# A change to a kernel

A Trainium2 kernel in raw Bass. Each change is traced through the code before it is run; then its result is given, and at the end why.

## The kernel

This version passes the check below. Parts that the changes do not touch are left out, as marked.

~~~python
from contextlib import ExitStack
import numpy as np
import concourse.bass as bass
from concourse import mybir
F32 = mybir.dt.float32
BF16 = mybir.dt.bfloat16
U16 = mybir.dt.uint16
U8 = mybir.dt.uint8
F16 = mybir.dt.float16
ACT = mybir.ActivationFunctionType
ALU = mybir.AluOpType
AX = mybir.AxisListType
P = 128
D = 256
DC = D // P
H = 16
HD = D // H
BANK = 512
# ... lines 19 to 22 left out
def build(nc, a, out):
    NT = a["x"].shape[0] * a["x"].shape[1]
    NK = a["ctx_T"].shape[1]
    QT, KT = NT // P, NK // P
    UNITS = H * QT
# ... lines 28 to 32 left out
    TG = 4
    NG = QT // TG
    x_t = a["x"].rearrange("b t d -> (b t) d").rearrange("(n p) d -> p n d", p=P)
# ... lines 36 to 39 left out
    att_d = nc.dram_tensor("attention_outputs", [NG, P, TG, D], F32, kind="Internal").ap()
    top = ExitStack()
    with top:
        def sb(name, shape, dt, ctx=top):
            return ctx.enter_context(nc.sbuf_tensor(name, shape, dt))
        def ps(name, shape, dt, ctx):
            per_bank = BANK * 4 // mybir.dt.size(dt)
            used = int(np.prod(shape[1:]))
            whole = ctx.enter_context(nc.psum_tensor(name, [P, -(-used // per_bank) * per_bank], dt))
            names = [f"d{i}" for i in range(len(shape) - 1)]
            return whole[:, 0:used].rearrange(f"p ({' '.join(names)}) -> p {' '.join(names)}",
                                              **dict(zip(names, shape[1:])))
        def sem(name, ctx=top):
            return ctx.enter_context(nc.semaphore(name))
        x_all = sb("x_all", [P, QT, D], F32)
        ident = sb("ident", [P, P], F32)
        ident_h = sb("ident_h", [P, P], BF16)
        ones = sb("ones", [P, P], F32)
        eps = sb("eps", [P, 1], F32)
        mean_var = sb("mean_var", [P, QT, 2], F32)
        rstd = sb("rstd", [P, QT], F32)
# ... lines 61 to 66 stand in the diff
        pre = ExitStack()
        wkv_sb = sb("wkv_sb", [P, DC, 2 * D], F32, pre)
        b_all = sb("b_all", [P, 3 * D], F32, pre)
        b_parts = sb("b_parts", [P, 3 * D], BF16, pre)
        ones_h = sb("ones_h", [P, P], BF16, pre)
        v_amax = sb("v_amax", [P, D], F32, pre)
        wq_sb = sb("wq_sb", [P, DC, D], F32, pre)
        v_f = sb("v_f", [P, KT, D], F32, pre)
        s_wkv = sem("key_value_weights_loaded")
        s_bkv = sem("biases_loaded")
        s_wq = sem("query_weights_loaded")
        s_x = sem("x_loaded")
        s_zero = sem("constants_filled")
        s_id = sem("constants_ready")
        s_vd = sem("values_stored", mid)
        with nc.Block() as block:
            @block.sync
            def _(sp):
                def weights(dst, src, s):
                    sp.dma_start(dst[:], src.rearrange("(c p) n -> p c n", p=P)).then_inc(s, 16)
# ... lines 87 to 94 left out
            def _(pool):
                nc.gpsimd.memset(b_all[:], 0.0).then_inc(s_zero, 1)
                nc.gpsimd.memset(ident[:], 0.0).then_inc(s_zero, 1)
# ... lines 98 to 101 left out
                for m in (ident, ident_h):
# ... lines 103 to 144 left out
        def after(it):
            return it + START + 1
        def heads(ap):
            return ap.rearrange("p g (h d) -> p (g h) d", d=HD)
        def spread(ap):
            return ap.rearrange("p g h -> p (g h)").unsqueeze(2).to_broadcast([P, G * H, HD])
        def part(i, r):
            return k_parts[i][:, :, :, r, :].rearrange("p g h d -> p (g h) d")
        with nc.Block() as block:
            cT_d = a["ctx_T"].rearrange("(c p) n -> p c n", p=P)
            @block.sync
            def _(sp):
                def load(it, i):
                    sp.dma_start(cT[i][:], cT_d[:, :, bass.ds(it * G * P, G * P)]).then_inc(s_c[i], 16)
                load(0, 0)
                load(1, 1)
                sp.dma_start(x_all[:], x_t).then_inc(s_x, 16)
                for dst, src in ((wq_sb, a["L0_xattn_Wq"]), (wp_sb, a["L0_xattn_Wp"])):
                    sp.dma_start(dst[:], src.rearrange("(c p) n -> p c n", p=P)).then_inc(s_wq, 16)
                with sp.Fori(0, NI // 2 - 1) as k:
# ... lines 165 to 170 left out
            def _(pool):
                pool.sem_inc(s_kd, START)
                pool.sem_inc(s_kp, START)
                def first_remainder(it, i):
                    pool.wait_ge(s_k0, after(it))
                    pool.sem_inc(s_zero, 1)
                    nc.gpsimd.tensor_tensor(heads(k_b[i][:]), heads(k_a[i][:]), part(i, 0), ALU.subtract).then_inc(s_kd, 1)
                def second_remainder(it, i):
                    pool.wait_ge(s_k1, after(it))
                    pool.sem_inc(s_zero, 1)
                    nc.gpsimd.tensor_tensor(part(i, 2), heads(k_b[i][:]), part(i, 1), ALU.subtract).then_inc(s_kp, 1)
                def store(it, i):
                    pool.wait_ge(s_kts, after(it))
                    pool.dma_start(kT_d.rearrange("(c p) n -> p c n", p=P)[:, :, bass.ds(it * G * P, G * P)],
# ... lines 185 to 188 left out
                with pool.Fori(0, NI // 2 - 1) as k:
# ... lines 190 to 200 left out
            def _(pe):
                pe.sem_inc(s_kv, START)
                pe.sem_inc(s_ktp, START)
# ... lines 204 to 213 left out
                def turn(it, i):
                    pe.wait_ge(s_kp, after(it))
                    pe.wait_ge(s_kts, after(it - 2))
                    for g in range(G):
                        flat = k_parts[i][:, g].rearrange("p h r d -> p (h r d)")
                        for c in range(KC):
                            mm = nc.tensor.transpose(pKT[i][:, g, c * P:(c + 1) * P], flat[:, c * P:(c + 1) * P],
                                                     ident_h[:])
                    mm.then_inc(s_ktp, 1)
# ... lines 223 to 227 left out
                with pe.Fori(0, NI // 2 - 2) as k:
                    for i in range(2):
                        turn(k * 2 + i, i)
                        project(k * 2 + i + 3, k + 1 + i, 1 - i)
                turn(NI - 4, 0)
                project(NI - 1, NI // 2 - 1, 1)
                for it in range(NI - 3, NI):
                    turn(it, it % 2)
            @block.scalar
            def _(act):
                for s in (s_kc, s_vc, s_kts, s_k0, s_k1):
                    act.sem_inc(s, START)
                def copies(it, i):
# ... lines 241 to 243 left out
                    nc.scalar.copy(v_f[:, bass.ds(it * G, G), :], pKV[i][:, :, D:2 * D]).then_inc(s_vc, 1)
# ... lines 245 to 268 left out
                with act.Fori(1, NI // 2 - 2) as k:
# ... lines 270 to 286 left out
            def _(dve):
                dve.sem_inc(s_kq, START)
# ... lines 289 to 302 left out
                def quantise(it, i):
# ... lines 304 to 315 left out
                    link(nc.vector.tensor_scalar(k_r[:], k_s[:], ROUND, ROUND, ALU.add, ALU.subtract))
                    dve.wait_ge(s_kd, after(it - 2))
                    nc.vector.tensor_tensor(heads(k_a[i][:]), heads(k_r[:]), spread(k_st[:]), ALU.mult).then_inc(s_kq, 1)
                def statistics(t):
                    nc.vector.bn_stats(stats[:, bass.ds(t, 1), :].rearrange("p a n -> p (a n)"),
                                       x_all[:, bass.ds(t, 1), :].rearrange("p a n -> p (a n)")).then_inc(s_st, 1)
                def value_maximum(k):
                    dve.wait_ge(s_vc, after(2 * k + 1))
                    dve.wait_ge(s_vm, 2 * k + 1)
                    nc.vector.tensor_reduce(v_four[:], v_f[:, bass.ds(k * 2 * G, 2 * G), :].rearrange("p t c -> p c t"),
# ... lines 326 to 334 left out
                for i in range(2):
                    statistics(i)
                with dve.Fori(1, NI // 2) as k:
                    for i in range(2):
                        quantise(k * 2 + i, i)
                        statistics(k * 2 + i)
# ... lines 341 to 385 left out
        with nc.Block() as block:
            @block.gpsimd
            def _(pool):
                for it in range(NI_Q):
                    if it >= 2:
                        pool.wait_ge(s_xt, it - 1)
                    for g in range(G):
                        t = it * G + g
                        last = nc.gpsimd.tensor_scalar(xn[it % 2][:, g, :], x_all[:, t, :], mean_var[:, t, 0:1],
# ... lines 395 to 397 left out
            def _(pe):
                def project(it):
# ... lines 400 to 403 left out
                    for g in range(G):
                        for c in range(DC):
                            mm = nc.tensor.transpose(pX[i][:, g, c, :], xn[i][:, g, c * P:(c + 1) * P], ident[:])
# ... lines 407 to 418 left out
                def turn(it):
                    i = it % 2
                    pe.wait_ge(s_qi, it + 1)
                    if it >= 2:
                        pe.wait_ge(s_qts, it - 1)
                    for g in range(G):
                        for c in range(DC):
                            mm = nc.tensor.transpose(pQT[i][:, g, c, :], q_int[i][:, g, c * P:(c + 1) * P], ident_h[:])
                    mm.then_inc(s_qtp, 1)
                project(0)
                project(1)
                for it in range(NI_Q):
# ... lines 431 to 433 left out
                    if it >= 1:
                        turn(it - 1)
                    if it == V_FIRST:
                        for c in range(DC):
                            mm = nc.tensor.transpose(pV[:, c, :], v_amax[:, c * P:(c + 1) * P], ident[:])
# ... lines 439 to 445 left out
                turn(NI_Q - 1)
# ... lines 447 to 477 left out
            def _(dve):
# ... lines 479 to 483 left out
                def queries(it):
# ... lines 485 to 488 left out
                    link(nc.vector.tensor_scalar(q_step[:, 0:UNITS].rearrange("p (h t) -> p t h", h=H)
# ... lines 490 to 494 left out
                    nc.vector.tensor_scalar(q_int[i][:], q_a[:], ROUND, ROUND, ALU.add, ALU.subtract).then_inc(s_qi, 1)
                def value_steps():
# ... lines 497 to 502 left out
                    for c in range(DC):
                        nc.vector.tensor_scalar(v_diag[:, c, :], ident[:], v_step[:, c:c + 1], None,
                                                ALU.mult).then_inc(s_v, 1)
                        nc.vector.tensor_scalar(wps_sb[:, c, :], wp_sb[:, c, :], v_step[:, c:c + 1], None, ALU.mult)
                def round_values(b):
# ... lines 508 to 512 left out
                    nc.vector.tensor_tensor(part_v, part_v, v_rst[:].unsqueeze(1).to_broadcast([P, VB, D]),
                                            ALU.mult).then_inc(s_vi, 1)
                    dve.wait_ge(s_vi, b + 1)
                    nc.vector.tensor_scalar(v_int[:, :, b * VB:(b + 1) * VB, :].rearrange("p h k d -> p k h d"),
                                            part_v.rearrange("p k (h d) -> p k h d", d=HD), ROUND, ROUND, ALU.add,
# ... lines 518 to 540 left out
        k_area = x_all[:].rearrange("p t d -> p (t d)").bitcast(BF16)
# ... lines 542 to 549 left out
        WIDTH = ((4, 3, 4, 3, 2), (3, 4, 3, 4, 2))
        NM = len(WIDTH[0])
        RING = 2
        NE = 4
        EW = NK // NE
        EK = KT // NE
        EP = EK // 2
        PAIRS = KT // 2
        HEADS = NG * H
# ... lines 559 to 561 left out
        assert NM % RING == 1 and all(sum(w) * BANK == NK for w in WIDTH)
# ... lines 563 to 566 left out
        step = [sb(f"step{i}", [P, TG], F32, xs) for i in range(2)]
# ... lines 568 to 571 left out
        m_part = [sb(f"m_part{i}", [P, NM], F32, xs) for i in range(2)]
        m_rest = [sb(f"m_rest{i}", [P, NM], F32, xs) for i in range(2)]
# ... lines 574 to 592 left out
        s_mu = sem("scores_copied", xs)
# ... lines 594 to 603 left out
        s_as = sem("group_stored", xs)
        s_go = sem("transfer_may_begin", xs)
        s_turn = sem("values_may_be_staged", xs)
        def scored(u, j):
            return u * NM + j + 1
# ... lines 609 to 613 left out
        def slot(u, j):
            return ring[(u * NM + j) % RING]
# ... lines 616 to 620 left out
        def exists(u):
            return not isinstance(u, int) or 0 <= u < UNITS
        with nc.Block() as block:
            @block.sync
            def _(sp):
                def turn(u, t):
                    par = t % 2
                    for j in range(NE):
                        sp.wait_ge(s_eu, exped(u, j))
                        if exists(u - 2):
                            sp.sem_inc(s_go, 1)
                            sp.wait_ge(s_un, exped(u - 2, j))
                        sp.sem_inc(s_go, 1)
                        sp.dma_start(pairs[par][:, j * EP:(j + 1) * EP, :],
                                     n_op[par][:, j * EW:(j + 1) * EW].bitcast(U16),
# ... lines 636 to 644 stand in the diff
                    cols = bass.ds(g * TG * P, TG * P)
                    pool.dma_start(k_op[b][0:KR, :], kT_d[h * KR:(h + 1) * KR, :]).then_inc(s_k[b], 16)
                    for r in range(PARTS):
                        pool.dma_start(q_op[b][r * HD:(r + 1) * HD, :], qT_d[h * HD:(h + 1) * HD, cols]
                                       ).then_inc(s_qh[b], 16)
                def load_values(h, b):
                    pool.dma_start(v_st[b][:], v_d[h]).then_inc(s_v[b], 16)
                def stage_steps(g, h):
                    nc.gpsimd.tensor_copy(step[h % 2][:], q_step[:, bass.ds(g * TG + h * QT, TG)]).then_inc(s_st, 1)
                def stage_values(b):
                    nc.gpsimd.tensor_copy(v_op[b][:, :, 0:HD], v_st[b][:].rearrange("p (k d) -> p k d", d=HD)
                                          ).then_inc(s_vo, 1)
                def values(i, b, h, more):
                    pool.wait_ge(s_v[b], (i + 2 - b) * 8)
                    ge(pool, s_av, (i - 1) * TG)
                    pool.sem_inc(s_turn, 1)
                    stage_values(b)
                    if more:
                        pool.wait_ge(s_vo, i + 1)
                        pool.sem_inc(s_turn, 1)
                        load_values((h + 2) % H, b)
                def keys(g, h, i):
                    pool.wait_ge(s_mu, scored((i - 2) * TG + TG - 1, NM - 1))
                    stage_steps(g, h)
                    load_keys(g, h, h % 2)
                def store(g):
                    pool.wait_ge(s_fin, (g + 1) * H)
                    pool.sem_inc(s_turn, 1)
                    pool.dma_start(att_d[bass.ds(g, 1)].rearrange("a p t d -> (a p) t d"), att_g[:]).then_inc(s_as, 16)
                def unpack(u, t, j):
# ... lines 675 to 678 left out
                    pool.sem_inc(s_turn, 1)
                    src = pairs[par][:, j * EP:(j + 1) * EP, :].rearrange("p a b -> p (a b)").bitcast(U8).rearrange(
                        "p (a b c) -> p a c b", c=2, b=P)
                    nc.gpsimd.tensor_copy(nT[par][:, j * EK:(j + 1) * EK, :].rearrange("p (a c) b -> p a c b", c=2), src
                                          ).then_inc(s_un, 1)
                def head(g, h, i):
                    for t in range(TG):
# ... lines 686 to 694 left out
                        if t == 1 and (not isinstance(i, int) or 2 <= i + 1 < HEADS):
# ... lines 696 to 714 left out
                with pool.Fori(1, NG - 1) as g:
                    for h in range(H):
                        head(g, h, g * H + h)
                for h in range(H):
                    head(NG - 1, h, (NG - 1) * H + h)
                store(NG - 1)
                pool.wait_ge(s_as, 16 * NG)
            @block.tensor
            def _(pe):
                def scores(j, b, t):
                    at, width = span(t % 2, j)
                    if j == NM - 1 or j == NM - 3:
# ... lines 727 to 749 left out
                def period(i, hp, t):
                    u = i * TG + t
                    for x in PE_STEPS:
                        if x[0] in "MN":
                            j, ahead = int(x[1]), 1 if x[0] == "M" else 2
                            if exists(u + ahead):
# ... lines 756 to 759 left out
                                pe.wait_ge(s_mu, scored(u + ahead, j - RING))
# ... lines 761 to 772 left out
                for j in range(NM + 2):
                    if j >= RING:
                        pe.wait_ge(s_mu, j + 1 - RING)
                    scores(j % NM, 0, j // NM)
# ... lines 777 to 779 left out
                with pe.Fori(1, HEADS // 2 - 1) as pair:
# ... lines 781 to 783 left out
                for hp in range(2):
                    for t in range(TG):
                        period(HEADS - 2 + hp, hp, t)
                for t in range(TG - 2, TG):
                    for half in range(2):
                        value_product(UNITS - TG + t, HEADS - 1, 1, t, half)
                fold_groups(HEADS - 1)
            @block.vector
            def _(dve):
                def copy_scores(u, j, b, t):
                    at, width = span(t % 2, j)
                    first, last = at // EW, (at + width * BANK - 1) // EW
                    if j == 0 or first < last or at % EW == 0:
                        ge(dve, s_eu, exped(u - 2, last))
                    dve.wait_ge(s_m, scored(u, j))
                    nc.vector.tensor_scalar(score[t % 2][:, at:at + width * BANK], slot(t, j)[:, 0:width * BANK],
                                            step[b][:, t:t + 1], None, ALU.mult, ALU.min,
                                            accum_out=m_part[t % 2][:, j:j + 1]).then_inc(s_mu, 1)
                def make_bias(u, par):
                    dve.wait_ge(s_mu, scored(u, NM - 1))
                    nc.vector.tensor_scalar(m_rest[par][:], m_part[par][:], LN255, None, ALU.add, ALU.min,
# ... lines 805 to 825 left out
                for g in range(CG):
                    nc.vector.tensor_scalar(fold[32 * g:32 * g + 32, :], ident[32 * g:32 * g + 32, 32 * g:32 * g + HD],
                                            1.0, None, ALU.mult).then_inc(s_fold, 1)
                dve.wait_ge(s_st, 1)
                for j in range(NM):
# ... lines 831 to 834 left out
                with dve.Fori(1, NG - 1) as g:
# ... lines 836 to 838 left out
                for h in range(H):
                    for t in range(TG):
                        period(NG - 1, h, t)
                invert(HEADS - 1)
            @block.scalar
            def _(act):
# ... lines 845 to 862 left out
                def finish(i, g, h):
                    if h == 0:
                        ge(act, s_as, g * 16)
# ... lines 866 to 888 left out
                with act.Fori(1, NG) as g:
# ... lines 890 to 892 left out
                denominators(HEADS - 1, 1)
                copy_products(HEADS - 1)
                finish(HEADS - 1, NG - 1, H - 1)
        xs.close()
        def layer_norm(which, stats):
            with ExitStack() as ln:
                s_st = sem(f"statistics_{which}", ln)
                s_sd = sem(f"deviation_{which}", ln)
                with nc.Block() as block:
                    @block.vector
                    def _(dve):
                        for t in range(QT):
                            last = nc.vector.bn_aggr(mean_var[:, t, :], stats[:, t, :])
                        last.then_inc(s_st, 1)
                        dve.wait_ge(s_sd, 1)
                        nc.vector.reciprocal(rstd[:], std[:])
                    @block.scalar
                    def _(act):
# ... lines 911 to 949 stand in the diff
                    pe.wait_ge(s_r, after(t - 2))
                    for c in range(DC):
                        mm = nc.tensor.matmul(pY[i], aT[i][:, c, :], wps_sb[:, c, :], start=c == 0, stop=c == DC - 1)
                    mm.then_inc(s_y, 1)
                turn(0)
                for t in range(QT):
                    if t + 1 < QT:
                        turn(t + 1)
                    project(t, t % 2)
            @block.scalar
            def _(act):
                act.sem_inc(s_ac, START)
                with act.Fori(0, QT // 2) as k:
                    for i in range(2):
                        t = k * 2 + i
                        act.wait_ge(s_at, after(t))
                        act.wait_ge(s_y, after(t - 2))
                        nc.scalar.copy(aT[i][:], pA[i]).then_inc(s_ac, 1)
# ... lines 968 to 983 stand in the diff
        mid.close()
        B = 64
        NB = P // B
        KH = 4
        GH = H // KH
        KD = KH * HD
        QK = D + KD
        HC = P // HD
        RMS_EPS = 1e-6
        layer_norm("first", stats_ln)
        sa = ExitStack()
        wqkv_sb = sb("wqkv_sb", [P, DC, QK + KD], F32, sa)
        wo_sb = sb("wo_sb", [P, DC, D], F32, sa)
        rope = sb("rope", [P, 2, HD], F32, sa)
# ... lines 998 to 1026 left out
        with nc.Block() as block:
            @block.sync
            def _(sp):
                at = 0
                for src in (a["L0_attn_Wq"], a["L0_attn_Wk"], a["L0_attn_Wv"]):
                    n = src.shape[1]
                    sp.dma_start(wqkv_sb[:, :, at:at + n], src.rearrange("(c p) n -> p c n", p=P)).then_inc(s_sw, 16)
# ... lines 1034 to 1038 left out
            def _(pool):
                nc.gpsimd.memset(rms_eps[:], RMS_EPS).then_inc(s_ep, 1)
                for t in range(QT):
                    if t >= 2:
                        pool.wait_ge(s_yt, t - 1)
                    nc.gpsimd.tensor_scalar(y_n[t % 2][:], x_all[:, t, :], mean_var[:, t, 0:1], rstd[:, t:t + 1],
                                            ALU.subtract, ALU.mult).then_inc(s_yn, 1)
            @block.tensor
            def _(pe):
                def turn(t, i):
                    pe.wait_ge(s_yn, t + 1)
                    for c in range(DC):
                        mm = nc.tensor.transpose(pB[i][:, c, :], y_n[i][:, c * P:(c + 1) * P], ident[:])
                    mm.then_inc(s_yt, 1)
# ... lines 1053 to 1064 left out
                turn(0, 0)
                with pe.Fori(0, QT // 2 - 1) as k:
                    for i in range(2):
                        t = k * 2 + i
                        pe.wait_ge(s_yc, t + 1)
                        turn(t + 1, 1 - i)
# ... lines 1071 to 1073 left out
                turn(QT - 1, 1)
# ... lines 1075 to 1078 left out
            def _(act):
                act.sem_inc(s_yc, 1)
                act.sem_inc(s_sq, 1)
# ... lines 1082 to 1084 left out
                def square(t, i):
                    act.wait_ge(s_pr, t + 1)
                    for n, (lo, hi) in enumerate(((0, D), (D, QK))):
                        act.wait_ge(s_sq, 2 * t + n + 1)
                        nc.scalar.activation(sq_out[:, 0:hi - lo], pC[i][:, lo:hi], ACT.Square,
                                             accum_out=squares[:, bass.ds(t, 1), n:n + 1].rearrange("p a b -> p (a b)")
                                             ).then_inc(s_sq, 1)
                copy_tokens(0, 0)
                with act.Fori(0, QT // 2 - 1) as k:
# ... lines 1094 to 1102 left out
            def _(dve):
                dve.sem_inc(s_cp, 2 * START)
                cos, sin = rope[:, 0, :], rope[:, 1, :]
                HH = HD // 2
                def copies(t, i):
                    dve.wait_ge(s_pr, t + 1)
                    dve.wait_ge(s_sq, 2 * t + 3)
                    nc.vector.tensor_copy(qkv[:, bass.ds(t, 1), :].rearrange("p a n -> p (a n)"),
                                          pC[i][:, 0:QK + KD]).then_inc(s_cp, 1)
                    nc.vector.tensor_copy(v_sw[:, bass.ds(t, 1), :].rearrange("p a n -> p (a n)"),
                                          pS[i][:]).then_inc(s_cp, 1)
                def rotate(m, i):
                    qk = qkv[:, bass.ds(m * RT, RT), 0:QK].rearrange("p t (h d) -> p t h d", d=HD)
                    r = rot[i][:].rearrange("p t (h d) -> p t h d", d=HD)
                    dve.wait_ge(s_cp, 2 * after(m * RT + RT - 1))
                    for half in range(2):
                        to, frm = slice(half * HH, (half + 1) * HH), slice((1 - half) * HH, (2 - half) * HH)
                        nc.vector.tensor_tensor(r[:, :, :, to], qk[:, :, :, frm],
                                                sin[:, to].unsqueeze(1).unsqueeze(1).to_broadcast(
                                                    [P, RT, QK // HD, HH]), ALU.mult).then_inc(s_ro, 1)
                    dve.wait_ge(s_ro, 2 * m + 2)
                    nc.vector.tensor_tensor(qk, qk, cos.unsqueeze(1).unsqueeze(1).to_broadcast([P, RT, QK // HD, HD]),
                                            ALU.mult).then_inc(s_rc, 1)
                    dve.wait_ge(s_rc, m + 1)
                    nc.vector.tensor_tensor(qk, qk, r, ALU.add).then_inc(s_rf, 1)
                dve.wait_ge(s_sw, 5 * 16)
                with dve.Fori(0, QT // (2 * RT)) as k:
# ... lines 1130 to 1136 left out
                nc.vector.tensor_reduce(head_mask[:], ident[:].rearrange("p (h d) -> p h d", d=HD), AX.X, ALU.add)
# ... lines 1138 to 1142 left out
                nc.vector.tensor_tensor(qkv[:, :, D:QK], qkv[:, :, D:QK],
                                        rms_r[:, :, 1:2].to_broadcast([P, QT, KD]), ALU.mult)
# ... lines 1145 to 1163 left out
        p_last = ps("p_last", [P, 2, D], F32, s3)
# ... lines 1165 to 1169 left out
        s_bd = sem("keys_placed", s3)
        s_vz = sem("values_cleared", s3)
        s_vb = sem("values_placed", s3)
        s_l = sem("logits_ready", s3)
        s_lc = sem("softmax_steps", s3)
        s_lm = sem("logit_maximum", s3)
        s_ls = sem("logits_shifted", s3)
        s_p = sem("probabilities_ready", s3)
        s_pt = sem("probabilities_transposed", s3)
        s_pc = sem("probabilities_copied", s3)
        s_en = sem("values_mixed", s3)
        s_ec = sem("mixed_normalised", s3)
        s_et = sem("mixed_transposed", s3)
        s_ect = sem("mixed_transposed_copied", s3)
        s_o = sem("self_output_ready", s3)
# ... lines 1185 to 1195 stand in the diff
                for i in range(2):
                    nc.gpsimd.memset(v_bd[i][:], 0.0).then_inc(s_vz, 1)
                pool.wait_ge(s_vz, 2)
                for i in range(2):
                    for half in range(2):
                        nc.gpsimd.memset(v_bd[i][half * B:(half + 1) * B, :, :, 2 * HD + half:2 * HD + half + 1],
                                         1.0).then_inc(s_vz, 1)
                def place_keys(t, i):
                    pool.wait_ge(s_qkc, after(t))
                    pool.wait_ge(s_l, after(t - 2))
                    for c in range(DC):
                        for b in range(NB):
# ... lines 1208 to 1214 stand in the diff
                    place_keys(t, t % 2)
                pipelined(pool, step)
            @block.tensor
            def _(pe):
                for s in (s_qk, s_l, s_pt, s_en, s_et, s_o):
                    pe.sem_inc(s, START)
                def keys(t, i):
                    pe.wait_ge(s_kr, after(t))
                    pe.wait_ge(s_qkc, after(t - 1))
                    for c in range(DC):
                        nc.tensor.transpose(pK[:, 0, c, :], q_s[i][:, c * P:(c + 1) * P], ident[:])
                        mm = nc.tensor.transpose(pK[:, 1, c, :], k_rep[i][:].rearrange("p h d -> p (h d)")
                                                 [:, c * P:(c + 1) * P], ident[:])
                    mm.then_inc(s_qk, 1)
                def logits(t, i):
# ... lines 1230 to 1236 left out
                    mm.then_inc(s_l, 1)
                def turn_probabilities(t, i):
                    pe.wait_ge(s_p, after(t))
                    pe.wait_ge(s_pc, after(t - 1))
                    for h in range(H // 2):
                        mm = nc.tensor.transpose(pP[:, h, :], prob[i][:, 2 * h:2 * h + 2, :]
                                                 .rearrange("p h s -> p (h s)"), ident[:])
                    mm.then_inc(s_pt, 1)
                def mix(t, i):
                    pe.wait_ge(s_pc, after(t))
                    pe.wait_ge(s_vb, 2 * NB * after(t))
                    for b in range(NB):
                        for h in range(H // 2):
                            mm = nc.tensor.matmul(pE[b * B:(b + 1) * B, h, :], pT_s[:, h, b * B:(b + 1) * B],
                                                  v_bd[i][:, b, 2 * h // GH], start=True, stop=True)
                    mm.then_inc(s_en, 1)
                def turn_mixed(t):
                    pe.wait_ge(s_ec, after(t))
                    for c in range(DC):
                        mm = nc.tensor.transpose(pF[:, c, :], enc[:].rearrange("p h d -> p (h d)")
                                                 [:, c * P:(c + 1) * P], ident[:])
                    mm.then_inc(s_et, 1)
                def output(t):
                    pe.wait_ge(s_ect, after(t))
                    pe.wait_ge(s_x2, after(t - 1))
# ... lines 1262 to 1277 stand in the diff
                keys(2, 0)
                turn_probabilities(0, 0)
                pipelined(pe, step)
            @block.scalar
            def _(act):
                for s, n in ((s_kr, 1), (s_qkc, 1), (s_p, 1), (s_pc, 1), (s_ect, 1), (s_vb, 2 * NB)):
                    act.sem_inc(s, n * START)
                act.wait_ge(s_vz, 6)
                def gather(t, i):
                    act.wait_ge(s_qk, after(t - 2))
                    nc.scalar.copy(q_s[i][:], qkv[:, bass.ds(t, 1), 0:D].rearrange("p a n -> p (a n)"))
                    k_src = qkv[:, bass.ds(t, 1), D:QK].rearrange("p a (k d) -> p (a k) d", d=HD)
                    nc.scalar.copy(k_rep[i][:].rearrange("p (k g) d -> p k g d", g=GH),
                                   k_src.unsqueeze(2).to_broadcast([P, KH, GH, HD])).then_inc(s_kr, 1)
                def copy_keys(t, i):
                    act.wait_ge(s_qk, after(t))
                    act.wait_ge(s_l, after(t - 2))
                    act.wait_ge(s_bd, DC * NB * after(t - 2))
                    nc.scalar.copy(qT[i][:], pK[:, 0])
                    nc.scalar.copy(kT[i][:], pK[:, 1]).then_inc(s_qkc, 1)
                def place_values(t, i):
                    own = qkv[:, bass.ds(t, 1), QK:QK + KD].rearrange("p a (k d) -> p (a k) d", d=HD)
                    other = v_sw[:, bass.ds(t, 1), :].rearrange("p a (k d) -> p (a k) d", d=HD)
                    act.wait_ge(s_en, after(t - 2))
                    for b in range(NB):
                        for half in range(2):
                            rows = slice(half * B, (half + 1) * B)
                            src = own if b == half else other
                            nc.scalar.copy(v_bd[i][rows, b, :, half * HD:(half + 1) * HD], src[rows]).then_inc(s_vb, 1)
                def exponential(t, i):
                    act.wait_ge(s_ls, after(t))
                    act.wait_ge(s_pt, after(t - 2))
# ... lines 1310 to 1316 stand in the diff
                    if left >= 4:
                        gather(t + 4, i)
                    if left >= 1:
                        place_values(t + 1, 1 - i)
                        exponential(t + 1, 1 - i)
                    if left >= 3:
                        copy_keys(t + 3, 1 - i)
                    act.wait_ge(s_et, after(t))
                    act.wait_ge(s_o, after(t - 1))
                    nc.scalar.copy(eT[:], pF).then_inc(s_ect, 1)
                gather(0, 0)
                gather(1, 1)
                copy_keys(0, 0)
                gather(2, 0)
                copy_keys(1, 1)
                gather(3, 1)
                place_values(0, 0)
                exponential(0, 0)
                copy_keys(2, 0)
                pipelined(act, step)
            @block.vector
            def _(dve):
                for s in (s_lm, s_ls, s_lc, s_ec, s_x2):
                    dve.sem_inc(s, START)
                def maximum(t, i):
                    dve.wait_ge(s_l, after(t))
                    nc.vector.tensor_reduce(l_max[:], pL[i][:], AX.X, ALU.max).then_inc(s_lm, 1)
                def shift(t, i):
                    dve.wait_ge(s_lm, after(t))
# ... lines 1346 to 1352 stand in the diff
                    dve.wait_ge(s_en, after(t))
                    nc.vector.reciprocal(p_rec[:], pE[:, :, 2 * HD:VW]).then_inc(s_lc, 1)
                    dve.wait_ge(s_lc, after(t))
                    dve.wait_ge(s_et, after(t - 1))
                    nc.vector.tensor_tensor(enc[:].rearrange("p (h a) d -> p h a d", a=2),
# ... lines 1358 to 1363 stand in the diff
                    dve.wait_ge(s_x2, after(t))
                    nc.vector.bn_stats(stats_ln[:, bass.ds(t, 1), :].rearrange("p a n -> p (a n)"), row)
                maximum(0, 0)
                shift(0, 0)
                pipelined(dve, step)
        s3.close()
        sa.close()
        layer_norm("second", stats_ln)
        E = a["gate"].shape[1]
        F = a["down"].shape[0]
        NE = a["member"].shape[0] // PARTS
        SH = NE - E
        NF = -(-F // P)
        rows = [min(P, F - f * P) for f in range(NF)]
        TB = 4
        NBLK = QT // TB
        SCALE = 2.5
        assert NF % 2 == 0
        mo = ExitStack()
# ... lines 1383 to 1393 left out
        before = sb("before", [P, E, E], F32, r1)
# ... lines 1395 to 1411 left out
        s_r = sem("router_logits_ready", r1)
# ... lines 1413 to 1417 left out
        with nc.Block() as block:
            @block.sync
            def _(sp):
                sp.dma_start(gate_sb[:], a["gate"].rearrange("(c p) n -> p c n", p=P)).then_inc(s_gw, 16)
                for dst, src in ((wg_sb, a["up_gate"]), (wu_sb, a["up"])):
                    sp.dma_start(dst[:], src.rearrange("(c p) n -> p c n", p=P)).then_inc(s_mw, 16)
# ... lines 1424 to 1427 left out
                sp.dma_start(wd_sb[0:rows[-1], NF - 1, :], a["down"][(NF - 1) * P:F, :]).then_inc(s_mw, 16)
# ... lines 1429 to 1435 left out
            def _(pe):
                def turn(t, i):
                    pe.wait_ge(s_zn, t + 1)
                    for c in range(DC):
                        mm = nc.tensor.transpose(pZ[i][:, c, :], z_n[i][:, c * P:(c + 1) * P], ident[:])
                    mm.then_inc(s_zt, 1)
                pe.wait_ge(s_gw, 16)
                for t in range(QT):
                    if t >= 2:
                        pe.wait_ge(s_zc, t - 1)
                    turn(t, t % 2)
# ... lines 1447 to 1455 left out
                mm.then_inc(s_r, 1)
# ... lines 1457 to 1462 left out
            def _(act):
# ... lines 1464 to 1466 left out
                act.wait_ge(s_r, 1)
# ... lines 1468 to 1473 left out
            def _(dve):
# ... lines 1475 to 1479 left out
                for t in range(QT):
                    if t >= 2:
                        dve.wait_ge(s_zt, t - 1)
                    nc.vector.tensor_scalar(z_n[t % 2][:], x_all[:, t, :], mean_var[:, t, 0:1], rstd[:, t:t + 1],
                                            ALU.subtract, ALU.mult).then_inc(s_zn, 1)
                mine = score[:].unsqueeze(3).to_broadcast([P, QT, E, E])
                other = score[:].unsqueeze(2).to_broadcast([P, QT, E, E])
# ... lines 1487 to 1490 left out
                link(nc.vector.tensor_tensor(eq[:], eq[:], before[:].unsqueeze(1).to_broadcast([P, QT, E, E]),
                                             ALU.mult))
                link(nc.vector.tensor_tensor(gt[:], gt[:], eq[:], ALU.add))
                link(nc.vector.tensor_reduce(rank[:], gt[:], AX.X, ALU.add))
                link(nc.vector.tensor_scalar(rank[:], rank[:], 1.5, None, ALU.is_lt))
                link(nc.vector.tensor_tensor(chosen[:], score[:], rank[:], ALU.mult))
                link(nc.vector.tensor_reduce(total[:], chosen[:], AX.X, ALU.add))
                link(nc.vector.tensor_scalar(total[:], total[:], 1e-20, None, ALU.add))
                link(nc.vector.reciprocal(total_r[:], total[:]))
                link(nc.vector.tensor_tensor(chosen[:], chosen[:], total_r[:].unsqueeze(2).to_broadcast([P, QT, E]),
# ... lines 1501 to 1526 left out
        with nc.Block() as block:
            @block.tensor
            def _(pe):
                for s in (s_up, s_d):
                    pe.sem_inc(s, START)
                def up(blk, f, i):
                    n = blk * NF + f
                    cols, r = slice(f * P, f * P + rows[f]), rows[f]
                    pe.wait_ge(s_h, after(n - 2))
                    for dst, w in ((pGt[i], wg_sb), (pUp[i], wu_sb)):
                        for c in range(DC):
                            nc.tensor.matmul(dst[0:r, :], w[:, c, cols],
                                             zT[:, c, bass.ds(blk * TB, TB), :].rearrange("p t n -> p (t n)"),
                                             start=c == 0, stop=c == DC - 1)
                    nc.tensor.matmul(pWt[i][0:r, :], member[:, cols], wT[:, bass.ds(blk * TB * P, TB * P)],
                                     start=True, stop=True).then_inc(s_up, 1)
                def down(blk, t):
                    m = blk * TB + t
                    pe.wait_ge(s_a, after(m - 2))
                    for f in range(NF):
                        if t == 0 and f >= NF - 2:
                            pe.wait_ge(s_h, after(blk * NF + f))
                        mm = nc.tensor.matmul(pDn[t % 2], hidden[0:rows[f], f, t * P:(t + 1) * P],
                                              wd_sb[0:rows[f], f, :], start=f == 0, stop=f == NF - 1)
                    mm.then_inc(s_d, 1)
                with pe.Fori(0, NBLK) as blk:
# ... lines 1553 to 1557 left out
            def _(act):
                act.sem_inc(s_si, START)
                with act.Fori(0, NBLK) as blk:
                    for f in range(NF):
# ... lines 1562 to 1564 left out
                        nc.scalar.activation(h_gate[f % 2][0:rows[f], :], pGt[f % 2][0:rows[f], :],
                                             ACT.Silu).then_inc(s_si, 1)
            @block.vector
            def _(dve):
                for s in (s_hu, s_h, s_a):
                    dve.sem_inc(s, START)
                def gated(blk, f, i):
                    dve.wait_ge(s_si, after(blk * NF + f))
                    dve.wait_ge(s_h, after(blk * NF + f - 2))
                    nc.vector.tensor_tensor(h_up[i][0:rows[f], :], h_gate[i][0:rows[f], :], pUp[i][0:rows[f], :],
                                            ALU.mult).then_inc(s_hu, 1)
                def weighted(blk, f, i):
                    dve.wait_ge(s_hu, after(blk * NF + f))
                    dve.wait_ge(s_d, after(blk * TB - 1))
                    nc.vector.tensor_tensor(hidden[0:rows[f], f, :], h_up[i][0:rows[f], :], pWt[i][0:rows[f], :],
                                            ALU.mult).then_inc(s_h, 1)
                with dve.Fori(0, NBLK) as blk:
# ... lines 1582 to 1584 left out
                    for t in range(TB):
                        m = blk * TB + t
                        row = x_all[:, bass.ds(m, 1), :].rearrange("p a d -> p (a d)")
                        dve.wait_ge(s_d, after(m))
                        nc.vector.tensor_tensor(row, row, pDn[t % 2], ALU.add).then_inc(s_a, 1)
            @block.sync
            def _(sp):
                with sp.Fori(0, NBLK) as blk:
                    sp.wait_ge(s_a, after(TB * (blk + 1) - 1))
                    sp.dma_start(out_t[:, bass.ds(blk * TB, TB), :], x_all[:, bass.ds(blk * TB, TB), :]
# ... lines 1595 to 1607 left out
def lay_out(inputs):
# ... lines 1609 to 1613 left out
    def up(shared, experts):
        shared, experts = np.asarray(shared), np.asarray(experts)
        rows = np.concatenate([shared, experts.reshape(-1, experts.shape[-1])])
        return np.ascontiguousarray(rows.T)
# ... lines 1618 to 1636 left out
~~~

## The check

Each version is built for the chip and then run in the instruction-level simulator with its race detector on. The run must end, and the outputs must be finite and agree with the reference within bounds. A version can fail by a data race, a semaphore race, a deadlock, NaN or inf, wrong values, a read of memory that it has not written, or a refusal by the build. The simulator fills memory that was never written with NaN and refuses most reads of bytes that still belong to an earlier tile.

## Change 1, to the kernel above

~~~diff
--- before.py
+++ after.py
@@ -61,6 +61,10 @@
         std = sb("std", [P, QT], F32)
         stats_ln = sb("stats_ln", [P, QT, 6], F32)
         mid = ExitStack()
+        EARLY = NG // 2
+        att_early = sb("att_early", [P, EARLY, TG, D], F32, mid)
+        s_ge = sem("early_groups_loaded", mid)
+        s_xa = sem("x_loaded_again", mid)
         wp_sb = sb("wp_sb", [P, DC, D], F32, mid)
         wps_sb = sb("wps_sb", [P, DC, D], F32, mid)
         q_step = sb("q_step", [P, UNITS + 2], F32, mid)
@@ -636,9 +640,25 @@
                                      transpose=True).then_inc(s_n[par][j], 16)
                 for t in range(TG):
                     turn(t, t)
-                with sp.Fori(1, HEADS) as i:
+                with sp.Fori(1, (EARLY + 1) * H) as i:
                     for t in range(TG):
                         turn(i * TG + t, t)
+                sp.wait_ge(s_as, 16 * EARLY)
+                sp.sem_inc(s_go, 1)
+                sp.dma_start(att_early[:], att_d[0:EARLY].rearrange("g p t d -> p g t d")).then_inc(s_ge, 16)
+                with sp.Fori((EARLY + 1) * H, HEADS - 1) as i:
+                    for t in range(TG):
+                        turn(i * TG + t, t)
+                for t in range(TG):
+                    if t == 0:
+                        sp.wait_ge(s_mu, scored(UNITS - TG - 1, NM - 1))
+                        sp.sem_inc(s_go, 1)
+                        sp.dma_start(x_all[:, 0:QT // 2], x_t[:, 0:QT // 2]).then_inc(s_xa, 16)
+                    if t == TG - 1:
+                        sp.wait_ge(s_mu, scored(UNITS - 1, NM - 1))
+                        sp.sem_inc(s_go, 1)
+                        sp.dma_start(x_all[:, QT // 2:QT], x_t[:, QT // 2:QT]).then_inc(s_xa, 16)
+                    turn(UNITS - TG + t, t)
             @block.gpsimd
             def _(pool):
                 def load_keys(g, h, b):
@@ -911,39 +931,41 @@
                         act.wait_ge(s_st, 1)
                         nc.scalar.activation(std[:], mean_var[:, :, 1], ACT.Sqrt, bias=eps[:]).then_inc(s_sd, 1)
         pj = ExitStack()
-        att = sb("att", [P, NG, TG, D], F32, pj)
+        att = sb("att", [P, NG - EARLY, TG, D], F32, pj)
         aT = [sb(f"aT{i}", [P, DC, P], F32, pj) for i in range(2)]
         bp_all = sb("bp_all", [P, D], F32, pj)
         pA = [ps(f"pA{i}", [P, DC, P], F32, pj) for i in range(2)]
         pY = [ps(f"pY{i}", [P, D], F32, pj) for i in range(2)]
-        s_g = [sem(f"group_loaded{g}", pj) for g in range(NG)]
+        s_g = [sem(f"group_loaded{g}", pj) for g in range(NG - EARLY)]
         s_at = sem("heads_transposed", pj)
         s_ac = sem("heads_transposed_copied", pj)
         s_y = sem("projected", pj)
         s_r = sem("projection_added", pj)
         s_xb = sem("bias_added", pj)
-        s_xa = sem("x_and_bias_loaded", pj)
+        s_bl = sem("projection_bias_loaded", pj)
         with nc.Block() as block:
             @block.sync
             def _(sp):
-                for g in range(NG):
-                    sp.dma_start(att[:, g], att_d[g]).then_inc(s_g[g], 16)
-                    if g == 0:
-                        sp.dma_start(x_all[:], x_t).then_inc(s_xa, 16)
                 sp.dma_start(bp_all[:], a["L0_xattn_bp"].rearrange("(a n) -> a n", a=1).to_broadcast([P, D])
-                             ).then_inc(s_xa, 16)
+                             ).then_inc(s_bl, 16)
+                for g in range(EARLY, NG):
+                    sp.dma_start(att[:, g - EARLY], att_d[g]).then_inc(s_g[g - EARLY], 16)
             @block.tensor
             def _(pe):
                 pe.sem_inc(s_at, START)
                 pe.sem_inc(s_y, START)
                 def turn(t):
                     i = t % 2
-                    if t % TG == 0:
-                        pe.wait_ge(s_g[t // TG], 16)
+                    g = t // TG
+                    if t == 0:
+                        pe.wait_ge(s_ge, 16)
+                    if g >= EARLY and t % TG == 0:
+                        pe.wait_ge(s_g[g - EARLY], 16)
+                    src = att_early[:, g] if g < EARLY else att[:, g - EARLY]
                     if t >= 2:
                         pe.wait_ge(s_ac, after(t - 2))
                     for c in range(DC):
-                        mm = nc.tensor.transpose(pA[i][:, c, :], att[:, t // TG, t % TG, c * P:(c + 1) * P], ident[:])
+                        mm = nc.tensor.transpose(pA[i][:, c, :], src[:, t % TG, c * P:(c + 1) * P], ident[:])
                     mm.then_inc(s_at, 1)
                 def project(t, i):
                     pe.wait_ge(s_ac, after(t))
@@ -968,16 +990,20 @@
             @block.vector
             def _(dve):
                 dve.sem_inc(s_r, START)
+                dve.wait_ge(s_bl, 16)
                 dve.wait_ge(s_xa, 2 * 16)
-                nc.vector.tensor_tensor(x_all[:], x_all[:], bp_all[:].unsqueeze(1).to_broadcast([P, QT, D]),
-                                        ALU.add).then_inc(s_xb, 1)
-                dve.wait_ge(s_xb, 1)
-                with dve.Fori(0, QT // 2) as k:
-                    for i in range(2):
-                        t = k * 2 + i
+                def add_bias(m):
+                    rows = x_all[:, bass.ds(m * TG, TG), :]
+                    nc.vector.tensor_tensor(rows, rows, bp_all[:].unsqueeze(1).to_broadcast([P, TG, D]),
+                                            ALU.add).then_inc(s_xb, 1)
+                with dve.Fori(0, NG) as m:
+                    add_bias(m)
+                    for i in range(TG):
+                        t = m * TG + i
                         row = x_all[:, bass.ds(t, 1), :].rearrange("p a d -> p (a d)")
                         dve.wait_ge(s_y, after(t))
-                        nc.vector.tensor_tensor(row, row, pY[i], ALU.add).then_inc(s_r, 1)
+                        dve.wait_ge(s_xb, m + 1)
+                        nc.vector.tensor_tensor(row, row, pY[i % 2], ALU.add).then_inc(s_r, 1)
                         dve.wait_ge(s_r, after(t))
                         nc.vector.bn_stats(stats_ln[:, bass.ds(t, 1), :].rearrange("p a n -> p (a n)"), row)
         pj.close()
@@ -1185,11 +1211,13 @@
         s_x2 = sem("self_residual_added", s3)
         with nc.Block() as block:
             def pipelined(eng, step):
-                with eng.Fori(0, QT // 2 - 2) as k:
+                for t in range(2):
+                    step(t, t, 4, t == 0)
+                with eng.Fori(1, QT // 2 - 2) as k:
                     for i in range(2):
-                        step(k * 2 + i, i, 4)
+                        step(k * 2 + i, i, 4, False)
                 for t in range(QT - 4, QT):
-                    step(t, t % 2, QT - 1 - t)
+                    step(t, t % 2, QT - 1 - t, False)
             @block.gpsimd
             def _(pool):
                 pool.sem_inc(s_bd, DC * NB * START)
@@ -1208,7 +1236,7 @@
                             nc.gpsimd.tensor_tensor(
                                 k_bd[i][:, c, b], kT[i][:, c, b * B:(b + 1) * B].unsqueeze(1).to_broadcast([P, HC, B]),
                                 head_mask[:].unsqueeze(2).to_broadcast([P, HC, B]), ALU.mult).then_inc(s_bd, 1)
-                def step(t, i, left):
+                def step(t, i, left, first):
                     if left >= 3:
                         place_keys(t + 3, 1 - i)
                 for t in range(3):
@@ -1262,16 +1290,19 @@
                     for c in range(DC):
                         mm = nc.tensor.matmul(pG, eT[:, c, :], wo_sb[:, c, :], start=c == 0, stop=c == DC - 1)
                     mm.then_inc(s_o, 1)
-                def step(t, i, left):
+                def step(t, i, left, first):
                     if left >= 1:
                         logits(t + 1, 1 - i)
                     mix(t, i)
                     if left >= 3:
                         keys(t + 3, 1 - i)
+                    if not first:
+                        output(t - 1)
                     turn_mixed(t)
                     if left >= 1:
                         turn_probabilities(t + 1, 1 - i)
-                    output(t)
+                    else:
+                        output(t)
                 keys(0, 0)
                 keys(1, 1)
                 logits(0, 0)
@@ -1310,7 +1341,7 @@
                     nc.scalar.activation(prob[i][:], l_sub[i][:], ACT.Exp,
                                          scale=rms_r[:, bass.ds(t, 1), 0:1].rearrange("p a b -> p (a b)")
                                          ).then_inc(s_p, 1)
-                def step(t, i, left):
+                def step(t, i, left, first):
                     act.wait_ge(s_pt, after(t))
                     act.wait_ge(s_en, after(t - 1))
                     nc.scalar.copy(pT_s[:], pP[:]).then_inc(s_pc, 1)
@@ -1346,7 +1377,7 @@
                     dve.wait_ge(s_p, after(t - 2))
                     nc.vector.tensor_tensor(l_sub[i][:], pL[i][:], l_max[:].unsqueeze(2).to_broadcast([P, H, B]),
                                             ALU.subtract).then_inc(s_ls, 1)
-                def step(t, i, left):
+                def step(t, i, left, first):
                     if left >= 1:
                         maximum(t + 1, 1 - i)
                         shift(t + 1, 1 - i)
@@ -1358,6 +1389,11 @@
                                             pE[:, :, 0:2 * HD].rearrange("p h (a d) -> p h a d", d=HD),
                                             p_rec[:].unsqueeze(3).to_broadcast([P, H // 2, 2, HD]),
                                             ALU.mult).then_inc(s_ec, 1)
+                    if not first:
+                        residual(t - 1)
+                    if left == 0:
+                        residual(t)
+                def residual(t):
                     row = x_all[:, bass.ds(t, 1), :].rearrange("p a d -> p (a d)")
                     dve.wait_ge(s_o, after(t))
                     nc.vector.tensor_tensor(row, row, pG, ALU.add).then_inc(s_x2, 1)
~~~

### Trace

1. The hunks, in order.
- Lines 61-66: new SBUF tensor `att_early` [128, EARLY, 4, 256] f32 in `mid`; semaphores `s_ge`, `s_xa` in `mid`.
- Lines 636-644: the sync loop of the attention block is split; one DMA `att_d[0:EARLY]` to `att_early` after `s_as`; two DMAs reload the halves of `x_all` after `s_mu`.
- Lines 911-949: `att` and `s_g` shrink to NG - EARLY; the reload of `x_all` leaves this block; `s_bl` counts the bias load; PE `turn` reads `att_early` or `att`.
- Lines 968-983: the bias add is cut into groups of TG rows; `s_xb` counts groups; `pY[i % 2]`.
- Lines 1185-1214: `pipelined` peels steps 0 and 1 and passes `first`.
- Lines 1262-1277: PE `output(t - 1)` moves into step t, ahead of `turn_mixed(t)`.
- Lines 1310-1316: signature only.
- Lines 1346-1363: DVE `residual(t - 1)` moves into step t, behind the write of `enc`.

2. Sizes. `sum(w) * BANK == NK` gives NK = 16 × 512 = 8192. NM = 5, NE = 4, H = 16, TG = 4. NT is not printed. `statistics(k * 2 + i)` runs once per trip up to NI and indexes `x_all` rows, which suggests QT = NI, with NI set in lines left out. `att_early` takes EARLY × 4 × 256 × 4 = EARLY × 4096 bytes per partition, half the size of `x_all` (QT × 1024 bytes, EARLY = QT/8). It is allocated ahead of `pre` and lives through the key and attention blocks. Most allocations of those blocks are left out, so the total against 208 KiB cannot be formed. `v_f` alone is 64 × 256 × 4 = 64 KiB, so this stays an open risk.

3. Early load. `store(g)` adds 16 to `s_as` for each group. Can `sp.wait_ge(s_as, 16 * EARLY)` be met by a mix of stores in flight? `store(g + 1)` waits on `s_fin` ≥ (g + 2)H, and `finish(i, g + 1, 0)` begins with `ge(act, s_as, (g + 1) * 16)`. So store g has fully landed before store g + 1 is issued, and 16·EARLY means groups 0 to EARLY - 1 are in `att_d`. Is the value reachable? The sync queue has by then issued heads 0 to (EARLY + 1)H - 1, one whole group past the last store needed. The line that calls `store` inside `head` is left out. If store EARLY is issued meanwhile, it writes `att_d[EARLY]`, outside the range read.

4. Loop cover on the sync queue: head 0 peeled, heads 1 to (EARLY + 1)H - 1, heads (EARLY + 1)H to HEADS - 2, then units UNITS - 4 to UNITS - 1, which is head HEADS - 1 since HEADS × TG = UNITS. `t` still runs 0 to 3. Every unit is turned once.

5. Reload of `x_all`. `k_area` aliases `x_all` as bf16, so the attention block uses those bytes; the carving in lines 542 to 549 is left out. `copy_scores(u, j)` waits on `s_m` ≥ scored(u, j) and raises `s_mu` to scored(u, j). So `s_mu` ≥ scored(u, 4) means all score matmuls of units 0 to u are complete. First reload: u = UNITS - 5, the last unit of head HEADS - 2, which has parity 0. Second reload: u = UNITS - 1, the last unit of head HEADS - 1, parity 1. The passing `keys` guards a refill of `k_op[h % 2]` with the same form, `scored((i - 2) * TG + TG - 1, NM - 1)`. The waits therefore fit `k_op[0]` in the first half and `k_op[1]` in the second. One key buffer is 8192 × 2 = 16384 bytes, half of `x_all` when QT = 32. Whether the halves coincide with the two buffers rests on the omitted lines.

6. Do the new waits block their own producers? At t = 0 the queue has issued turns up to UNITS - 5. Each turn u waited on `exped(u, j)`, and the exponentials follow the scores through `make_bias`, so scored(UNITS - 5, 4) is already met. At t = 3 the turns up to UNITS - 2 are issued. `copy_scores(UNITS - 1, j)` needs `s_eu` of unit UNITS - 3 and `s_m`, and PE runs scores ahead of the value products. None of the printed waits names the turn of unit UNITS - 1. The two reloads share `s_xa`, but the only wait is for the full 32.

7. Projection block. The removed reload is replaced: DVE waits `s_bl` ≥ 16 and `s_xa` ≥ 32 before it touches `x_all`, and PE waits `s_ge` ≥ 16 at t = 0. For g ≥ EARLY, `s_g[g - EARLY]` pairs with `att[:, g - EARLY]` loaded from `att_d[g]`, one semaphore per DMA; `pool.wait_ge(s_as, 16 * NG)` closed the stores in the block before. `src[:, t % TG, ...]` is [128, 128] f32 in SBUF. On DVE, trip m = 0: `add_bias(0)` writes rows 0 to 3 and raises `s_xb` to 1; rows 0 to 3 wait for `s_xb` ≥ 1. Trip m = 1: `add_bias(1)` writes rows 4 to 7, disjoint from row 3 that the preceding `bn_stats` reads. With TG = 4, `i % 2` equals `t % 2`, the bank `project(t, t % 2)` writes. `s_r` and `s_y` keep one increment per t.

8. `pipelined`: t = 0, 1 peeled with i = t, the loop gives t = 2 to QT - 5, the tail QT - 4 to QT - 1. `output` runs for t - 1 in steps 1 to QT - 1 and for QT - 1 at `left == 0`; `residual` matches. Each runs once, in order.

9. Cycle test in step t. PE: `output(t - 1)` needs `s_ect` after(t - 1) and `s_x2` after(t - 2). The `eT` copy of ACT step t - 1 needs `s_et` after(t - 1), from PE step t - 1, and `s_o` after(t - 2), also from PE step t - 1. `residual(t - 2)` sits in DVE step t - 1 and needs `s_o` after(t - 2). `logits(t + 1)` and `keys(t + 3)` precede `output(t - 1)` and depend on ACT work of step t - 1 or earlier. DVE step t needs `mix(t)` and `output(t - 1)`, both ahead of `turn_mixed(t)`. At t = 1, `output(0)` needs after(-1) = START, preloaded. At the last step, `output(QT - 1)` needs `residual(QT - 2)`, which DVE issues before `residual(QT - 1)`. No cycle arises.

10. Buffers in that block. `eT`: ACT writes copy t after `s_o` after(t - 1); PE reads it after `s_ect` after(t). `pG`: written after `s_x2` after(t - 1), read after `s_o` after(t). `pF`: `turn_mixed(t)` has no wait of its own on the copy of t - 1, but `output(t - 1)` ahead of it on PE waits on `s_ect` after(t - 1), which holds the queue. Banks: `p_last` [128, 2, 256] is one bank and by its shape likely holds `pF` and `pG`; the binding is left out. The Trainium skill, PSUM — Partial Sum Buffer, states that two engines in one bank and quadrant collide even on disjoint columns, so this is traced next.

11. Suppose the shared bank. PE step t issues `output(t - 1)`, raising `s_o`, then `turn_mixed(t)`, which waits only on `s_ec` after(t). DVE raises `s_ec` after(t) with the `enc` write and then runs `residual(t - 1)`, whose wait `s_o` after(t - 1) is met. So the read of `pG` on DVE and the PE write of `pF` are released by the same event, with no semaphore between them. ACT's read of `pF` for t is also unordered with that residual. In the earlier order `residual(t - 1)` preceded the `enc` write of step t, so `s_ec` followed it. The same omitted lines 1165 to 1169 could give `pG` another bank: `pK` 1, `pL` 2 × 2, `pP` 2, and `pE` at 8 × 34 words plus `p_last` already total 9 if each stands alone, so banks are shared in this block. `p_last` with two slots of 256 likely serves two of `pE`, `pF`, `pG`, or another tensor is shared or narrower. `pE` needs more than 256 columns, which leaves `pF` and `pG`, each 256, as the two slots.

12. Weighing. The printed shapes point to `pF` and `pG` in the one bank of `p_last`, and the new order leaves DVE's read of `pG` unordered with PE's write and ACT's read of `pF` from step 1 onward, on every schedule. Earlier risks are possible only: SBUF space for `att_early` and the carving of `k_area`. The count of 9 banks remains unexplained by printed lines, so the binding is inferred. The forecast is a PSUM bank conflict, reported as a data race.

Verdict before the run: it fails with a data race (chance of passing: 30 in 100).

### Result

The version failed with a data race.

~~~text
PsumBankConflict: PSUM bank conflict (core 0): PE WRITE(p_last) and the earlier DVE READ(p_last) both use PSUM bank 7, partitions 0-31, and nothing orders them: the earlier instruction is DVE instruction #3874 and engine PE is only synchronized with DVE instructions through #3873.
Prior Instruction I-16693 : DVE TensorTensor wait:S[self_output_ready]>=3 out=[dt.float32@x_all_set:[[8192, 128], [1, 256]]] in=[dt.float32@x_all_set:[[8192, 128], [1, 256]], dt.float32@p_last_set:[[512, 128], [1, 256]]] op=AluOpType.add  update:S[self_residual_added]++1
Current Instruction I-16067 :  PE Matmult wait:S[mixed_normalised]>=4 out=[dt.float32@p_last_set+256:[[512, 128], [1, 128]]] in=[dt.float32@ident_set:[[128, 128], [1, 128]], dt.float32@enc_set:[[256, 128], [1, 128]]] start_tensor_calc=True stop_tensor_calc=True is_transpose=True tile_size=(128, 128) tile_position=(0, 0) 
~~~

## Trying a fix

Step 11 found this: DVE #3874 is `residual(0)` reading `p_last`, and the PE write at `p_last` + 256 is `turn_mixed(1)`. The repair must order them. A wait on `s_x2` in `turn_mixed` keeps the moved calls and also orders ACT's following read.

~~~diff
--- before.py
+++ after.py
@@ -1281,4 +1281,5 @@
                 def turn_mixed(t):
                     pe.wait_ge(s_ec, after(t))
+                    pe.wait_ge(s_x2, after(t - 1))
                     for c in range(DC):
                         mm = nc.tensor.transpose(pF[:, c, :], enc[:].rearrange("p h d -> p (h d)")
~~~

`residual(t - 1)` needs only `output(t - 1)`, issued ahead of `turn_mixed(t)`, so no cycle forms; at t = 0 the preload meets the wait. The next increment of `s_x2` follows `output(t)`, so it is ordered after the wait. The main risk is another bank shared through left-out lines, since `logits`, `mix` and `keys` now precede `output(t - 1)`. Their own waits make a pass likely. Chance of passing: 88 in 100.

The patched version passed the check.

The run confirms that the wait closes the conflict and brings no deadlock; the patched version was not run on a chip. It cures the fault and gives up the overlap of `turn_mixed(t)` with `residual(t - 1)`. "needs only `output(t - 1)`" is false: on DVE the residual also queues behind the `enc` write, which needs `mix(t)` and `turn_mixed(t - 1)`. Moving the residual ahead of that write is another place to mend.

## Why change 1 failed

The Trainium skill, PSUM — Partial Sum Buffer, gives the rule: two engines on one bank and quadrant at the same time collide, even on disjoint columns. Before the change the residual preceded the `enc` write on DVE, so `s_ec` covered it; the change put `residual(t - 1)` behind the `enc` write of step t, so it no longer does. On a chip, when the accesses overlap, the same page reports status 1004 and mostly wrong data for the colliding reader (not run).

The trace in hindsight. Step 11 decided it. Its binding of `pF` and `pG` to `p_last` was inferred from printed shapes, since the lines that bind them are left out, and the message confirms it with offsets 256 and 0. Its words that the residual's wait on `s_o` is met, and that one event releases both accesses, are too strong: the `enc` write does not wait for `output(t - 1)`, so the residual may still have to wait for `s_o` after `s_ec` is raised. The missing order between the residual and `turn_mixed(t)` holds either way. The row of 8192 elements in `x_all_set` confirms QT = 32, assumed in step 5. The space doubt of step 2 is settled, since the build went through. The carving of `k_area` in step 5 and the links in steps 3 and 6 rested on left-out lines; the patched version clears them for the simulator only. The count of 9 banks in step 11 used shapes inferred from the printed slices and stays unexplained.

To carry over. When a change moves a PSUM access in raw Bass, find every other tensor in the same bank and quadrants. Check that each other engine's access there is still ordered, before or after the moved one, by a chain of waits.
